# A change to a kernel

A Trainium2 kernel in Tile for eight cores. Each change is traced through the code before it is run; then its result is given, and at the end why.

## The inputs

From the reference program:

~~~python
kernel_name = 'mk_pixart_resid_d1_seqx_r4_f05788'
~~~

The reference program's inputs, by name, type and shape, before any split over the cores:

~~~text
x: bfloat16 [2, 1024, 256]
cond_1024: bfloat16 [2, 256]
ctx_1024: bfloat16 [2, 154, 256]
L0_xcond_q_mu: bfloat16 [1, 1, 256]
L0_xcond_q_logsig: bfloat16 [1, 1, 256]
L0_xcond_lnkv_g: bfloat16 [256]
L0_xcond_lnkv_b: bfloat16 [256]
L0_xcond_lnq_g: bfloat16 [256]
L0_xcond_lnq_b: bfloat16 [256]
L0_xcond_lnm_g: bfloat16 [256]
L0_xcond_lnm_b: bfloat16 [256]
L0_xcond_lnp_g: bfloat16 [256]
L0_xcond_lnp_b: bfloat16 [256]
L0_xcond_wk: bfloat16 [256, 256]
L0_xcond_bk: bfloat16 [256]
L0_xcond_wv: bfloat16 [256, 256]
L0_xcond_bv: bfloat16 [256]
L0_xcond_wq: bfloat16 [256, 256]
L0_xcond_bq: bfloat16 [256]
L0_xcond_wu: bfloat16 [256, 256]
L0_xcond_bu: bfloat16 [256]
L0_xcond_w1: bfloat16 [256, 256]
L0_xcond_b1: bfloat16 [256]
L0_xcond_w2: bfloat16 [256, 256]
L0_xcond_b2: bfloat16 [256]
L0_ffn_gate_w: bfloat16 [32, 256]
L0_ffn_gate_bias: bfloat16 [32]
L0_ffn_w_gate: bfloat16 [32, 128, 256]
L0_ffn_w_up: bfloat16 [32, 128, 256]
L0_ffn_w_down: bfloat16 [32, 256, 128]
L0_ffn_sh_gate: bfloat16 [256, 256]
L0_ffn_sh_up: bfloat16 [256, 256]
L0_ffn_sh_down: bfloat16 [256, 256]
~~~

## The kernel

This version passes the check below. Lines that stand in the diff are not repeated here, as marked.

~~~python
import numpy as np
import concourse.bass as bass
from concourse import mybir
from concourse.masks import make_identity
BF = mybir.dt.bfloat16
F32 = mybir.dt.float32
FR = mybir.dt.float32r
AF = mybir.ActivationFunctionType
OP = mybir.AluOpType
AX = mybir.AxisListType
ALL = [list(range(8))]
NP = 77
LNEXP, GELU = "natural_log_exp_and_others", "gelu_and_others"
def input_shard_spec():
    e = ("core_a", "core_b", "hbm")
    return {
        "x": ("core_a", ("core_b", "hbm"), None),
        "cond_1024": ("core_a", None),
        "ctx_1024": ("core_a", None, None),
        "L0_ffn_w_gate": (e, None, None),
        "L0_ffn_w_up": (e, None, None),
        "L0_ffn_w_down": (e, None, None),
    }
def kernel(tc, ins, outs):
    nc = tc.nc
    V, A, G, T, S = nc.vector, nc.scalar, nc.gpsimd, nc.tensor, nc.sync
    out = outs[0]
    X = lambda n: ins["L0_xcond_" + n].ap()
    W = lambda n: ins["L0_ffn_" + n].ap()
    with tc.sbuf_pool(name="per", bufs=1) as P, tc.sbuf_pool(name="wk", bufs=2) as K, \
            tc.psum_pool(name="ps", bufs=2) as Q:
        every = [P.tile([128, 8, 768], BF, name=f"every{e}") for e in range(4)]
        stx = [P.tile([128, 8, 4], F32, name=f"stx{t}") for t in range(3)]
# ... lines 34 to 80 stand in the diff
    for c in range(2):
# ... lines 82 to 87 stand in the diff
    mat(S, "shg", W("sh_gate"))
# ... lines 89 to 106 stand in the diff
    V.memset(mhalf[:], -0.5)
    epst = P.tile([128, 1], F32, name="epst")
    V.memset(epst[:], 1e-5)
# ... lines 110 to 115 stand in the diff
    def rsq(src, np_, name, scale=1.0):
        n = src.shape[1]
        l = K.tile([128, n], F32, name=name + "l")
        r = K.tile([128, n], F32, name=name + "r")
# ... lines 120 to 268 stand in the diff
            T.transpose(tp[:, b * 128:(b + 1) * 128], wnat[:, e, b * 128:(b + 1) * 128], idb[:])
        return tp
    def expert_out(e, tp):
        mine = P.tile([128, 768], BF, name=f"mine{e}")
        A.copy(out=mine[:], in_=tp[:])
        cc.remote_dma_broadcast_einops(every[e][:], mine[:], remote_sem=cc.sems[e], repeat="R p f -> S p R f")
        cc.wait_inc(cc.sems[e], 16, acquire=[every[e][:]])
    def shared_in(i):
        tp = bank("O", [128, 2, 256], BF)
        for c in range(2):
            for o in range(2):
                T.transpose(tp[:, c, o * 128:(o + 1) * 128], raw[["shg", "shu", "shd"][i]][:, o, c * 128:(c + 1) * 128],
                            idb[:])
        return tp
    def shared_out(i, tp):
        A.copy(out=sh[:, i], in_=tp[:])
    def gate_in():
        gps = bank("O", [128, 2, 32], BF)
        for c in range(2):
            T.transpose(gps[:, c], gwn[:, c * 128:(c + 1) * 128], idb[:32, :32])
        return gps
    def warm(n):
# ... lines 291 to 324 stand in the diff
            nm = K.tile([NP, 2], F32, name="nm")
            for m in range(2):
                V.tensor_tensor_reduce(out=ls[:, m], in0=lg[m][:], in1=Rb[:NP], scale=1.0, scalar=-3.0e38,
                                       op0=OP.mult, op1=OP.max, accum_out=nm[:, m:m + 1])
                V.tensor_scalar(out=st[:NP, m:m + 1], in0=nm[:, m:m + 1], scalar1=-1.0, scalar2=None, op0=OP.mult)
                A.activation(out=e[:, m], in_=ls[:, m], func=AF.Exp, bias=st[:NP, m:m + 1], scale=1.0,
                             accum_out=st[:NP, 2 + m:3 + m])
            cc.remote_dma_broadcast_einops(stx[t][:], st[:], remote_sem=cc.sems[4 + t], repeat="R p f -> S p R f")
            cc.wait_inc(cc.sems[4 + t], 16, acquire=[stx[t][:]])
# ... lines 334 to 342 stand in the diff
                nms.append((n_, mvs[j]))
            if t == 2:
                shared_out(0, ti[0])
            else:
                expert_out(2 * t, ti[0])
            grp = stx[t][:NP, bass.ds(off, 4), :]
            d = K.tile([NP, 2, 4], F32, name="d")
            for c in range(2):
                V.tensor_scalar(out=d[:, c], in0=grp[:, :, c], scalar1=st[:NP, c:c + 1], scalar2=-80.0,
                                op0=OP.subtract, op1=OP.max)
            w = K.tile([NP, 2, 4], F32, name="w")
            A.activation(out=w[:], in_=d[:], func=AF.Exp, scale=-1.0)
            if t == 2:
                shared_out(1, ti[1])
                t2 = shared_in(2)
                shared_out(2, t2)
                t3 = gate_in()
                A.copy(out=gwT[:], in_=t3[:])
            else:
                expert_out(2 * t + 1, ti[1])
            ws = K.tile([NP, 2, 4], F32, name="ws")
            Ss = K.tile([NP, 2], F32, name="Ss")
            for c in range(2):
                V.scalar_tensor_tensor(out=ws[:, c], in0=w[:, c], scalar=1.0, in1=grp[:, :, 2 + c],
                                       op0=OP.mult, op1=OP.mult, accum_out=Ss[:, c:c + 1])
            V.reciprocal(out=Ss[:], in_=Ss[:])
            fVU = K.tile([NP, 2, 258], FR, name="fVU")
            for m in range(2):
                V.tensor_scalar(out=fVU[:, m], in0=VU[:, m], scalar1=Ss[:, m:m + 1], scalar2=None, op0=OP.mult)
            A.preload_act_table_set(GELU)
            for j in J:
                for m in range(2):
                    T.matmul(up[j][:], lhsT=e[:, m, j * 128:(j + 1) * 128], rhs=fVU[:, m], start=False, stop=(m == 1))
            sn, np_, gT = [], [], []
            for j in J:
                rd = K.tile([128, 1], F32, name=f"rd{j}")
                V.reciprocal(out=rd[:], in_=up[j][:, 256:257])
                q = K.tile([128, 256], F32, name=f"sn{j}")
                V.scalar_tensor_tensor(out=q[:], in0=up[j][:, 0:256], scalar=rd[:], in1=s[j][:], op0=OP.mult,
                                       op1=OP.add)
                sn.append(q)
                np_.append(flip(bank, T, q, idf))
            rms = []
            warm(2)
            for j in J:
                jk = K.tile([128, 256], F32, name=f"jk{j}")
                m2 = K.tile([128, 1], F32, name=f"m2{j}")
                A.activation(out=jk[:], in_=sn[j][:], func=AF.Square, bias=nms[j][0][:], scale=1.0, accum_out=m2[:])
                v2 = K.tile([128, 1], F32, name=f"v2{j}")
                G.tensor_scalar(out=v2[:], in0=m2[:], scalar1=1.0 / 256, scalar2=1e-5, op0=OP.mult, op1=OP.add)
                rm = K.tile([128, 1], F32, name=f"rm{j}")
                G.tensor_tensor(out=rm[:], in0=v2[:], in1=mhalf[:], op=OP.pow)
                rms.append(rm)
            op = []
            nT = K.tile([128, 2, 256], FR, name="nT")
            for j in J:
                V.tensor_copy(out=nT[:, :, j * 128:(j + 1) * 128], in_=np_[j][:])
            hp = [bank("B", [128, 256]) for o in range(2)]
            rp = bank("O", [128, 2, 128])
            Rm = K.tile([128, 256], F32, name="Rm")
            for o in range(2):
                for c in range(2):
                    T.matmul(hp[o][:], lhsT=w1g[:, c, o * 128:(o + 1) * 128], rhs=nT[:, c],
                             start=(c == 0), stop=(c == 1))
                if o == 0:
                    for j in J:
                        T.transpose(rp[:, j], rms[j][:, 0:1].to_broadcast([128, 128]), idf[:])
            warm(2)
            A.copy(out=Rm[:], in_=rp[:].rearrange("p j k -> p (j k)"))
            for o in range(2):
                hh = K.tile([128, 256], F32, name="hh")
                V.tensor_tensor(out=hh[:], in0=hp[o][:], in1=Rm[:], op=OP.mult)
                gT.append(K.tile([128, 256], FR, name=f"gT{o}"))
# ... lines 416 to 422 stand in the diff
                for j in J:
                    T.matmul(op[j][:], lhsT=gT[c][:, j * 128:(j + 1) * 128], rhs=w2c[:, c], start=False, stop=(c == 1))
            warm(7)
            for j in J:
                s3.append(K.tile([128, 256], F32, name=f"s3{j}"))
                V.scalar_tensor_tensor(out=s3[j][:], in0=sn[j][:], scalar=nms[j][1][:, 0:1], in1=op[j][:],
                                       op0=OP.subtract, op1=OP.add)
                a.append(K.tile([128, 256], F32, name=f"a{j}"))
                G.tensor_tensor(out=a[j][:], in0=s3[j][:], in1=gp_b[:], op=OP.mult)
            mv3.append(mstat(s3[0][:], "lp0"))
            m3 = K.tile([128, 1], F32, name="m3")
            jk = K.tile([128, 256], F32, name="jk1")
            A.activation(out=jk[:], in_=s3[1][:], func=AF.Square, accum_out=m3[:])
            r3.append(rsq(mv3[0][:, 1:2], 128, "lp0"))
            r3.append(rsq(m3[:], 128, "lp1", scale=1.0 / 256))
            for j in J:
# ... lines 439 to 453 stand in the diff
        for c in range(2):
            T.transpose(tp[:, c], h[:, c * 128:(c + 1) * 128], idf[:])
        hi = P.tile([128, 2, 128], BF, name=f"hi{j}")
        lo = P.tile([128, 2, 128], BF, name=f"lo{j}")
        A.copy(out=hi[:], in_=tp[:])
        V.tensor_tensor(out=lo[:], in0=tp[:], in1=hi[:], op=OP.subtract)
        hTs.append((hi, lo))
    A.preload_act_table(AF.Silu)
    for j in J:
        rl = bank("B", [128, 32])
        for i, a in enumerate(hTs[j]):
            for c in range(2):
                T.matmul(rl[:], lhsT=a[:, c], rhs=gwT[:, c], start=(i + c == 0), stop=(i + c == 2))
        combs.append(route(K, P, V, A, rl, gb_b, tie, j))
    for j in J:
        hT, cb = hTs[j][0], combs[j]
        o = bank("O", [128, 256])
        gps = bank("A", [128, 2, 128])
        ups = bank("B", [128, 2, 128])
        for w_, ps in ((0, gps), (1, ups)):
            for q in range(2):
                for c in range(2):
                    T.matmul(ps[:, q], lhsT=sh[:, w_, c, q * 128:(q + 1) * 128], rhs=hT[:, c],
                             start=(c == 0), stop=(c == 1))
        sg = K.tile([128, 2, 128], BF, name="ssg")
        A.activation(out=sg[:], in_=gps[:], func=AF.Silu)
        ac = K.tile([128, 2, 128], BF, name="sac")
        V.tensor_tensor(out=ac[:], in0=ups[:], in1=sg[:], op=OP.mult)
        for q in range(2):
            T.matmul(o[:], lhsT=ac[:, q], rhs=sh[:, 2, q], start=(q == 0), stop=False)
        for b in range(8):
            ex = [(el, r) for el in range(4) for r in range(8)][b * 4:b * 4 + 4]
            cps = bank("C", [128, 4, 128])
            gps = bank("A", [128, 4, 128])
            ups = bank("B", [128, 4, 128])
            for k, (el, r) in enumerate(ex):
                ee = r * 4 + el
                T.matmul(cps[:, k], lhsT=cb[:, ee:ee + 1].to_broadcast([128, 128]), rhs=idb[:],
                         start=True, stop=True)
            for ps, base in ((ups, 256), (gps, 0)):
                for k, (el, r) in enumerate(ex):
                    for c in range(2):
                        T.matmul(ps[:, k], lhsT=every[el][:, r, base + c * 128:base + (c + 1) * 128],
                                 rhs=hT[:, c], start=(c == 0), stop=(c == 1))
            sg = K.tile([128, 4, 128], BF, name="sg")
            cs = K.tile([128, 4, 128], BF, name="cs")
            uc = K.tile([128, 4, 128], BF, name="uc")
            ac = K.tile([128, 4, 128], BF, name="ac")
            A.copy(out=cs[:], in_=cps[:])
            V.tensor_tensor(out=uc[:], in0=ups[:], in1=cs[:], op=OP.mult)
            A.activation(out=sg[:], in_=gps[:], func=AF.Silu)
            V.tensor_tensor(out=ac[:], in0=uc[:], in1=sg[:], op=OP.mult)
            for k, (el, r) in enumerate(ex):
                T.matmul(o[:], lhsT=ac[:, k], rhs=every[el][:, r, 512:768], start=False, stop=(b == 7 and k == 3))
        y = P.tile([128, 256], BF, name=f"y{j}")
        V.tensor_tensor(out=y[:], in0=o[:], in1=x2[j][:], op=OP.add)
        cc.remote_dma_broadcast_einops(yall[j][:], y[:], remote_sem=cc.sems[7 + j], repeat="R p f -> S p R f")
        cc.wait_inc(cc.sems[7 + j], 16, acquire=[yall[j][:]])
        S.dma_start(
            out=out[:, :, :].flatten_outer_dims().rearrange("(r p j) d -> p r j d", p=128, j=2)[:, :, j, :],
            in_=yall[j][:])
def flip(bank, T, z, idf):
    tp = bank("A", [128, 2, 128])
    for c in range(2):
        T.transpose(tp[:, c], z[:, c * 128:(c + 1) * 128], idf[:])
    return tp
def spread(bank, T, r, idf):
    rp = bank("O", [128, 128])
    T.transpose(rp[:], r[:, 0:1].to_broadcast([128, 128]), idf[:])
    return rp
def route(K, P, V, A, rl, gb_b, tie, j):
    th = K.tile([128, 32], F32, name="th")
    A.activation(out=th[:], in_=rl[:], func=AF.Tanh, scale=0.5)
    sc = K.tile([128, 32], F32, name="sc")
    V.tensor_scalar(out=sc[:], in0=th[:], scalar1=0.5, scalar2=0.5, op0=OP.mult, op1=OP.add)
    sb = K.tile([128, 8, 2, 2], F32, name="sb")
    V.tensor_tensor(out=sb[:].rearrange("p a b c -> p (a b c)"), in0=sc[:], in1=gb_b[:], op=OP.add)
    m = K.tile([128, 8, 2], F32, name="gm")
    sm = K.tile([128, 8, 2], F32, name="gsm")
    V.tensor_tensor(out=m[:], in0=sb[:, :, :, 0], in1=sb[:, :, :, 1], op=OP.max)
    V.tensor_tensor(out=sm[:], in0=sb[:, :, :, 0], in1=sb[:, :, :, 1], op=OP.add)
    g1 = K.tile([128, 8], F32, name="g1")
    g2 = K.tile([128, 8], F32, name="g2")
    V.tensor_tensor(out=g1[:], in0=m[:, :, 0], in1=m[:, :, 1], op=OP.add)
    V.tensor_tensor(out=g2[:], in0=sm[:, :, 0], in1=sm[:, :, 1], op=OP.max)
    V.tensor_tensor(out=g1[:], in0=g1[:], in1=g2[:], op=OP.max)
    t8 = K.tile([128, 8], F32, name="t8")
    V.max(out=t8[:], in_=g1[:])
    mk = K.tile([128, 8, 4], F32, name="mk")
    V.scalar_tensor_tensor(out=mk[:], in0=g1[:].unsqueeze(2).to_broadcast([128, 8, 4]), scalar=t8[:, 3:4],
                           in1=sb[:].rearrange("p a b c -> p a (b c)"), op0=OP.is_ge, op1=OP.mult)
    mf = mk[:].rearrange("p a b -> p (a b)")
    V.tensor_tensor(out=mf, in0=mf, in1=tie[:], op=OP.add)
    e8 = K.tile([128, 8], F32, name="e8")
    V.max(out=e8[:], in_=mf)
    w = K.tile([128, 32], F32, name="rw")
    sw = K.tile([128, 1], F32, name="sw")
    V.scalar_tensor_tensor(out=w[:], in0=mf, scalar=e8[:, 7:8], in1=sc[:], op0=OP.is_ge, op1=OP.mult,
                           accum_out=sw[:])
    V.tensor_scalar(out=sw[:], in0=sw[:], scalar1=1e-20, scalar2=None, op0=OP.add)
    V.reciprocal(out=sw[:], in_=sw[:])
    cb = P.tile([128, 32], BF, name=f"cb{j}")
    V.tensor_scalar(out=cb[:], in0=w[:], scalar1=sw[:], scalar2=2.5, op0=OP.mult, op1=OP.mult)
    return cb
~~~

## The check

Each version is built for the chip and then run in the instruction-level simulator with its race detector on. The run must end, and the outputs must be finite and agree with the reference within bounds. A version can fail by a data race, a semaphore race, a deadlock, NaN or inf, wrong values, a read of memory that it has not written, or a refusal by the build. The simulator fills memory that was never written with NaN and refuses most reads of bytes that still belong to an earlier tile. Tile gives a tile its slot at its first write; tiles of one tag take their slots in the order in which the code first writes them, while other ready work may be reordered; a deadlock over slots is found when the kernel is built.

## Change 1, to the kernel above

~~~diff
--- before.py
+++ after.py
@@ -34,47 +34,54 @@
         yall = [P.tile([128, 8, 256], BF, name=f"yall{j}") for j in range(2)]
         with tc.collective(replica_groups=ALL, sems=9,
                            shared_outs=[t[:] for t in every + stx + yall]) as cc:
-            with tc.manual_schedule(engines={mybir.EngineType.Activation}):
-                body(tc, nc, V, A, G, T, S, ins, out, X, W, P, K, Q, every, stx, yall, cc)
+            ET = mybir.EngineType
+            with tc.manual_schedule(engines={ET.Activation}):
+                with tc.manual_schedule(engines={ET.PE, ET.DVE}):
+                    r = body(tc, nc, V, A, G, T, S, ins, out, X, W, P, K, Q, every, stx, yall, cc)
+                ffn(tc, nc, V, A, G, T, S, out, P, K, every, yall, cc, *r)
 def body(tc, nc, V, A, G, T, S, ins, out, X, W, P, K, Q, every, stx, yall, cc):
     pid = V.partition_id()
     off = nc.s_assert_le((pid >> 2) << 2, 4)
     def bank(tag, shape, dt=F32):
         return Q.tile(shape, dt, tag=tag, name=tag)
+    raw = {}
+    def vec(eng, t, i, n):
+        eng.dma_start(out=t[i:i + 1, :], in_=X(n).unsqueeze(0))
+    def mat(eng, name, src):
+        t = P.tile([128, 2, 256], BF, name="raw_" + name)
+        eng.dma_start(out=t[:], in_=src.rearrange("(c p) j -> p c j", p=128))
+        raw[name] = t
+    def bcast(eng, name, src):
+        t = P.tile([128, src.shape[-1]], BF, name="bc_" + name)
+        eng.dma_start(out=t[:], in_=src.partition_broadcast(128))
+        return t
     ctx = P.tile([NP, 2, 256], BF, name="ctx")
     S.dma_start(out=ctx[:], in_=ins["ctx_1024"].ap()[0].rearrange("(p j) d -> p j d", j=2))
     x = P.tile([128, 2, 256], BF, name="x")
     A.dma_start(out=x[:], in_=ins["x"].ap()[0].rearrange("(p j) d -> p j d", j=2))
-    raw = {}
-    def mat(eng, name, src):
-        t = P.tile([128, 2, 256], BF, name="raw_" + name)
-        eng.dma_start(out=t[:], in_=src.rearrange("(c p) j -> p c j", p=128))
-        raw[name] = t
-    VA = ["lnkv_g", "lnkv_b", "bk", "lnq_g"]
-    VB = ["bv", "lnm_g", "lnm_b", "b1"]
-    vecs = [P.tile([4, 256], BF, name=f"vecs{i}") for i in range(2)]
-    for i, n in enumerate(VA):
-        G.dma_start(out=vecs[0][i:i + 1, :], in_=X(n).unsqueeze(0))
-    def bcast(eng, name, src):
-        t = P.tile([128, src.shape[-1]], BF, name="bc_" + name)
-        eng.dma_start(out=t[:], in_=src.partition_broadcast(128))
-        return t
+    VN = [["lnkv_g", "lnkv_b"], ["bk", "bv"], ["lnm_g", "lnm_b", "b1"]]
+    vecs = [P.tile([len(v), 256], BF, name=f"vecs{i}") for i, v in enumerate(VN)]
+    for i, n in enumerate(VN[0]):
+        vec(S, vecs[0], i, n)
+    ls_b = bcast(S, "ls", X("q_logsig")[0, 0])
     mat(S, "wk", X("wk"))
-    mat(A, "wq", X("wq"))
-    ls_b = bcast(S, "ls", X("q_logsig")[0, 0])
+    mat(S, "wq", X("wq"))
     mu_b = bcast(S, "mu", X("q_mu")[0, 0])
+    for i, n in enumerate(VN[1]):
+        vec(S, vecs[1], i, n)
+    lq_b = bcast(S, "lq", X("lnq_g"))
     mat(S, "wv", X("wv"))
     mat(S, "wu", X("wu"))
-    for i, n in enumerate(VB):
-        G.dma_start(out=vecs[1][i:i + 1, :], in_=X(n).unsqueeze(0))
+    idf = P.tile([128, 128], F32, name="idf")
+    make_identity(nc, idf[:])
+    for i, n in enumerate(VN[2]):
+        vec(G, vecs[2], i, n)
     rows = P.tile([1, 3, 256], BF, name="rows")
     G.dma_start(out=rows[:, 0], in_=X("bu").unsqueeze(0))
     G.dma_start(out=rows[:, 1], in_=X("b2").unsqueeze(0))
     G.dma_start(out=rows[:, 2], in_=ins["cond_1024"].ap())
     mat(S, "w1", X("w1"))
     mat(S, "w2", X("w2"))
-    gp_b = bcast(S, "gp", X("lnp_g"))
-    bp_b = bcast(S, "bp", X("lnp_b"))
     wnat = P.tile([128, 4, 768], BF, name="wnat")
     S.dma_start(out=wnat[:, :, 0:256], in_=W("w_gate").rearrange("e i h -> i e h"))
     S.dma_start(out=wnat[:, :, 256:512], in_=W("w_up").rearrange("e i h -> i e h"))
@@ -82,6 +89,8 @@
         S.dma_start(
             out=wnat[:, :, 512 + c * 128:640 + c * 128],
             in_=W("w_down")[:, c * 128:(c + 1) * 128, :].rearrange("e h i -> h e i"))
+    gp_b = bcast(S, "gp", X("lnp_g"))
+    bp_b = bcast(S, "bp", X("lnp_b"))
     gwn = P.tile([32, 256], BF, name="gwn")
     S.dma_start(out=gwn[:], in_=W("gate_w"))
     gb_b = bcast(S, "gb", W("gate_bias"))
@@ -89,18 +98,12 @@
     mat(S, "shu", W("sh_up"))
     mat(S, "shd", W("sh_down"))
     A.preload_act_table_set(LNEXP)
-    idb = P.tile([128, 128], BF, name="idb")
-    make_identity(nc, idb[:])
-    idf = P.tile([128, 128], F32, name="idf")
-    make_identity(nc, idf[:])
-    ones = P.tile([1, 128], BF, name="ones")
-    V.memset(ones[:], 1.0)
-    onesr = P.tile([1, 128], FR, name="onesr")
-    V.tensor_copy(out=onesr[:], in_=ones[:])
     one77 = P.tile([128, 128], F32, name="one77")
     V.memset(one77[:], 1.0)
-    one77r = P.tile([NP, 128], FR, name="one77r")
-    V.tensor_copy(out=one77r[:], in_=one77[:NP])
+    onesr = P.tile([1, 128], FR, name="onesr")
+    V.tensor_copy(out=onesr[:], in_=one77[:1])
+    eps77 = P.tile([NP, 128], FR, name="eps77")
+    V.tensor_scalar(out=eps77[:], in0=one77[:NP], scalar1=1e-8, scalar2=None, op0=OP.mult)
     mean_r = P.tile([128, 128], FR, name="mean_r")
     V.tensor_scalar(out=mean_r[:], in0=one77[:], scalar1=1.0 / 256, scalar2=None, op0=OP.mult)
     mhalf = P.tile([128, 1], F32, name="mhalf")
@@ -110,6 +113,11 @@
     stl = [P.tile([128, 4], F32, name=f"st{t}") for t in range(3)]
     for t in stl:
         V.memset(t[:], 0.0)
+    VU = P.tile([NP, 2, 258], FR, name="VU")
+    for m in range(2):
+        V.tensor_copy(out=VU[:, m, 256:258], in_=one77[:NP, 0:2])
+    idb = P.tile([128, 128], BF, name="idb")
+    V.tensor_copy(out=idb[:], in_=idf[:])
     tie = P.tile([128, 32], F32, name="tie")
     G.iota(tie[:], pattern=[[1, 32]], base=0, channel_multiplier=0, allow_small_or_imprecise_dtypes=True)
     G.tensor_scalar(out=tie[:], in0=tie[:], scalar1=-1e-30, scalar2=None, op0=OP.mult)
@@ -120,149 +128,170 @@
         A.activation(out=l[:np_], in_=src, func=AF.Ln, bias=epst[:np_], scale=scale)
         A.activation(out=r[:np_], in_=l[:np_], func=AF.Exp, scale=-0.5)
         return r
-    def stats(s, np_, name):
+    def bn(s, np_, name):
         st = K.tile([128, 6], F32, name=name + "st")
+        V.bn_stats(out=st[:np_], in_=s)
+        return st
+    def agg(st, np_, name):
         mv = K.tile([128, 2], F32, name=name + "mv")
-        V.bn_stats(out=st[:np_], in_=s)
         V.bn_aggr(out=mv[:np_], in_=st[:np_])
-        return mv, rsq(mv[:np_, 1:2], np_, name)
+        return mv
     def mstat(s, name):
-        st = K.tile([128, 6], F32, name=name + "st")
-        mv = K.tile([128, 2], F32, name=name + "mv")
-        V.bn_stats(out=st[:], in_=s)
-        V.bn_aggr(out=mv[:], in_=st[:])
-        return mv
-    def norm(dst, s, mean, r, np_):
-        V.tensor_scalar(out=dst, in0=s, scalar1=mean, scalar2=r[:np_], op0=OP.subtract, op1=OP.mult)
-    zc = [P.tile([NP, 256], F32, name=f"zc{j}") for j in range(2)]
-    for j in range(2):
-        mv, r = stats(ctx[:, j], NP, f"lc{j}")
-        norm(zc[j][:], ctx[:, j], mv[:NP, 0:1], r, NP)
+        return agg(bn(s, 128, name), 128, name)
+    J = range(2)
+    cst = [bn(ctx[:, j], NP, f"lc{j}") for j in J]
+    cmv = [agg(cst[j], NP, f"lc{j}") for j in J]
+    cr_ = [rsq(cmv[j][:NP, 1:2], NP, f"lc{j}") for j in J]
     E_b = P.tile([128, 256], F32, name="E_b")
     A.activation(out=E_b[:], in_=ls_b[:], func=AF.Exp)
+    xst = [bn(x[:, j], 128, f"lx{j}") for j in J]
+    zc = [P.tile([NP, 256], F32, name=f"zc{j}") for j in J]
+    for j in J:
+        V.tensor_scalar(out=zc[j][:], in0=ctx[:, j], scalar1=cmv[j][:NP, 0:1], scalar2=cr_[j][:NP],
+                        op0=OP.subtract, op1=OP.mult)
+    xmv = [agg(xst[j], 128, f"lx{j}") for j in J]
+    xr = [rsq(xmv[j][:, 1:2], 128, f"lx{j}") for j in J]
+    wr = {}
+    def conv(name):
+        t = P.tile([128, 2, 256], FR, name="r_" + name)
+        A.copy(out=t[:], in_=raw[name][:])
+        wr[name] = t
+    vcol = [P.tile([128, 2, len(v)], F32, name=f"vcol{i}") for i, v in enumerate(VN)]
+    def columns(i):
+        n = len(VN[i])
+        vps = bank("O", [128, 2, 4], BF)
+        for c in range(2):
+            T.transpose(vps[:, c, 0:n], vecs[i][:, c * 128:(c + 1) * 128], idb[:n, :n])
+        V.tensor_copy(out=vcol[i][:], in_=vps[:, :, 0:n])
+    def col(n, c):
+        i = [i for i in range(3) if n in VN[i]][0]
+        k = VN[i].index(n)
+        return vcol[i][:, c, k:k + 1]
+    columns(0)
+    N2 = 2 * NP
+    xps = [bank("B", [128, 2, NP]) for c in range(2)]
+    for c in range(2):
+        for j in J:
+            T.transpose(xps[c][:, j], zc[j][:, c * 128:(c + 1) * 128], idf[:NP, :NP])
+    a0 = []
+    for j in J:
+        a = K.tile([128, 256], F32, name=f"a{j}")
+        V.scalar_tensor_tensor(out=a[:], in0=x[:, j], scalar=xmv[j][:, 0:1], in1=E_b[:], op0=OP.subtract, op1=OP.mult)
+        a0.append(a)
+    conv("wk")
+    xinT = P.tile([128, 2, N2], FR, name="xinT")
+    V.tensor_scalar(out=xinT[:, 0], in0=xps[0][:].rearrange("p j n -> p (j n)"),
+                    scalar1=col("lnkv_g", 0), scalar2=col("lnkv_b", 0), op0=OP.mult, op1=OP.add)
+    A.activation(out=xinT[:, 1], in_=xps[1][:].rearrange("p j n -> p (j n)"), func=AF.Identity,
+                 scale=col("lnkv_g", 1), bias=col("lnkv_b", 1))
     s = [None, None]
-    for j in range(2):
-        mv, r = stats(x[:, j], 128, f"lx{j}")
-        a = K.tile([128, 256], F32, name=f"a{j}")
-        V.scalar_tensor_tensor(out=a[:], in0=x[:, j], scalar=mv[:, 0:1], in1=E_b[:], op0=OP.subtract, op1=OP.mult)
+    for j in J:
         s[j] = K.tile([128, 256], F32, name=f"s{j}")
-        V.scalar_tensor_tensor(out=s[j][:], in0=a[:], scalar=r[:], in1=mu_b[:], op0=OP.mult, op1=OP.add)
-    vcol = []
-    for i in range(2):
-        vps = bank("A", [128, 2, 4], BF)
-        t = P.tile([128, 2, 4], F32, name=f"vcol{i}")
-        for c in range(2):
-            T.transpose(vps[:, c], vecs[i][:, c * 128:(c + 1) * 128], idb[:4, :4])
-        V.tensor_copy(out=t[:], in_=vps[:])
-        vcol.append(t)
-    def col(n, c):
-        i = 0 if n in VA else 1
-        k = (VA if i == 0 else VB).index(n)
-        return vcol[i][:, c, k:k + 1]
-    lg16 = P.tile([128, 2], F32, name="lg16")
-    V.tensor_scalar(out=lg16[:], in0=vcol[0][:, :, 3], scalar1=16.0, scalar2=None, op0=OP.mult)
-    N2 = 2 * NP
-    xinT = P.tile([128, 2, N2], FR, name="xinT")
-    for c in range(2):
-        xps = bank("B", [128, 2, NP])
-        for j in range(2):
-            T.transpose(xps[:, j], zc[j][:, c * 128:(c + 1) * 128], idf[:NP, :NP])
-        V.tensor_scalar(out=xinT[:, c], in0=xps[:].rearrange("p j n -> p (j n)"),
-                        scalar1=col("lnkv_g", c), scalar2=col("lnkv_b", c), op0=OP.mult, op1=OP.add)
-    wr = {}
-    def conv(name, eng):
-        t = P.tile([128, 2, 256], FR, name="r_" + name)
-        if eng is A:
-            A.copy(out=t[:], in_=raw[name][:])
-        else:
-            eng.tensor_copy(out=t[:], in_=raw[name][:])
-        wr[name] = t
-    conv("wk", A)
+        V.scalar_tensor_tensor(out=s[j][:], in0=a0[j][:], scalar=xr[j][:], in1=mu_b[:], op0=OP.mult, op1=OP.add)
     wqp = bank("C", [128, 2, 256], BF)
     for c in range(2):
         for d in range(2):
             T.transpose(wqp[:, c, d * 128:(d + 1) * 128], raw["wq"][:, d, c * 128:(c + 1) * 128], idb[:])
+    columns(1)
+    kps = [bank("O", [128, N2]) for o in range(2)]
+    for o in range(2):
+        for c in range(2):
+            T.matmul(kps[o][:], lhsT=wr["wk"][:, c, o * 128:(o + 1) * 128], rhs=xinT[:, c],
+                     start=(c == 0), stop=(c == 1))
+    wqg = P.tile([128, 2, 256], F32, name="wqg")
+    wqs = P.tile([128, 2], F32, name="wqs")
     wqT = P.tile([128, 2, 256], FR, name="wqT")
-    A.copy(out=wqT[:], in_=wqp[:])
-    def proj(w, rhs, name, fin):
-        t = P.tile([128, 2, N2], FR, name=name)
-        for o in range(2):
-            ps = bank("A", [128, N2])
-            for c in range(2):
-                T.matmul(ps[:], lhsT=w[:, c, o * 128:(o + 1) * 128], rhs=rhs[:, c],
-                         start=(c == 0), stop=(c == 1))
-            fin(t[:, o], ps[:], o)
-        return t
-    addb = lambda n: (lambda d, s, o: V.tensor_scalar(out=d, in0=s, scalar1=col(n, o), scalar2=None, op0=OP.add))
-    kT = proj(wr["wk"], xinT, "kT", addb("bk"))
-    Au = P.tile([128, 2, N2], FR, name="Au")
+    for c in range(2):
+        V.tensor_tensor_reduce(out=wqg[:, c], in0=wqp[:, c], in1=lq_b[:], scale=16.0, scalar=0.0,
+                               op0=OP.mult, op1=OP.add, accum_out=wqs[:, c:c + 1])
+    V.tensor_scalar(out=wqs[:], in0=wqs[:], scalar1=-1.0 / 256, scalar2=None, op0=OP.mult)
+    for c in range(2):
+        A.activation(out=wqT[:, c], in_=wqg[:, c], func=AF.Identity, bias=wqs[:, c:c + 1], scale=1.0)
+    kT = P.tile([128, 2, N2], FR, name="kT")
+    A.activation(out=kT[:, 0], in_=kps[0][:], func=AF.Identity, bias=col("bk", 0), scale=1.0)
+    V.tensor_scalar(out=kT[:, 1], in0=kps[1][:], scalar1=col("bk", 1), scalar2=None, op0=OP.add)
+    class Stage:
+        pass
+    def stage_a(logits):
+        g = Stage()
+        g.Rb = K.tile([128, 256], F32, name="Rb")
+        g.sT = [K.tile([128, 2, 128], FR, name=f"sT{j}") for j in J]
+        g.mvs = [mstat(s[j][:], f"lq{j}") for j in J]
+        sp = [flip(bank, T, s[j], idf) for j in J]
+        rr = []
+        for j in J:
+            A.copy(out=g.sT[j][:], in_=sp[j][:])
+            rr.append(rsq(g.mvs[j][:, 1:2], 128, f"lq{j}"))
+        rp = []
+        logits(g, [(0, 0), (0, 1)])
+        rp.append(spread(bank, T, rr[0], idf))
+        logits(g, [(1, 0)])
+        rp.append(spread(bank, T, rr[1], idf))
+        logits(g, [(1, 1)])
+        for j in J:
+            A.copy(out=g.Rb[:, j * 128:(j + 1) * 128], in_=rp[j][:])
+        return g
+    ga = stage_a(lambda g, l: None)
+    conv("wv")
+    Am = P.tile([128, 2, N2], FR, name="Am")
+    aps = [bank("C", [128, N2]) for o in range(2)]
     for o in range(2):
-        ps = bank("A", [128, N2])
-        for c in range(2):
-            T.matmul(ps[:], lhsT=wqT[:, c, o * 128:(o + 1) * 128], rhs=kT[:, c], start=(c == 0), stop=(c == 1))
-        V.tensor_scalar(out=Au[:, o], in0=ps[:], scalar1=lg16[:, o:o + 1], scalar2=None, op0=OP.mult)
-    mps = bank("B", [128, N2])
-    for c in range(2):
-        T.matmul(mps[:], lhsT=mean_r[:], rhs=Au[:, c], start=(c == 0), stop=(c == 1))
-    Am = P.tile([128, 2, N2], FR, name="Am")
-    for o in range(2):
-        V.tensor_tensor(out=Am[:, o], in0=Au[:, o], in1=mps[:], op=OP.subtract)
-    VU = P.tile([NP, 2, 258], F32, name="VU")
-    eVU = P.tile([NP, 2, 258], FR, name="eVU")
-    G.memset(VU[:, :, 256:258], 1.0)
+        for c in range(2):
+            T.matmul(aps[o][:], lhsT=wqT[:, c, o * 128:(o + 1) * 128], rhs=kT[:, c], start=(c == 0), stop=(c == 1))
+    V.tensor_copy(out=Am[:, 0], in_=aps[0][:])
+    A.copy(out=Am[:, 1], in_=aps[1][:])
+    def center(dst, src, np_, name, eng):
+        mv = agg(bn(src, np_, name), np_, name)
+        eng.tensor_scalar(out=dst, in0=src, scalar1=mv[:np_, 0:1], scalar2=None, op0=OP.subtract)
     w1g = P.tile([128, 2, 256], FR, name="w1g")
     b1p = P.tile([128, 2], F32, name="b1p")
+    wuc = P.tile([128, 2, 256], FR, name="wuc")
     w2c = P.tile([128, 2, 256], FR, name="w2c")
-    crow = P.tile([1, 256], FR, name="crow")
+    crow = P.tile([1, 2, 256], FR, name="crow")
     def prep_values():
-        conv("wv", G)
-        conv("wu", G)
-        vT = proj(wr["wv"], xinT, "vT", addb("bv"))
+        for c in range(2):
+            center(wuc[:, c], raw["wu"][:, c], 128, f"wu{c}", V)
+        cr = P.tile([1, 2, 256], F32, name="cr")
+        V.tensor_tensor(out=cr[:, 1], in0=rows[:, 1], in1=rows[:, 2], op=OP.add)
+        center(crow[:, 0], rows[:, 0], 1, "cr0", V)
+        center(crow[:, 1], cr[:, 1], 1, "cr1", V)
+        vT = P.tile([128, 2, N2], FR, name="vT")
+        vps = [bank("C", [128, N2]) for o in range(2)]
+        for o in range(2):
+            for c in range(2):
+                T.matmul(vps[o][:], lhsT=wr["wv"][:, c, o * 128:(o + 1) * 128], rhs=xinT[:, c],
+                         start=(c == 0), stop=(c == 1))
+        for o in range(2):
+            A.activation(out=vT[:, o], in_=vps[o][:], func=AF.Identity, bias=col("bv", o), scale=1.0)
         for m in range(2):
             ps = bank("O", [NP, 256])
-            T.matmul(ps[:], lhsT=ones[:, :NP], rhs=rows[:, 0], start=True, stop=False)
-            for c in range(2):
-                T.matmul(ps[:], lhsT=vT[:, c, m * NP:(m + 1) * NP], rhs=wr["wu"][:, c], start=False, stop=(c == 1))
-            st = K.tile([128, 6], F32, name="vst")
-            mv = K.tile([128, 2], F32, name="vmv")
-            V.bn_stats(out=st[:NP], in_=ps[:])
-            V.bn_aggr(out=mv[:NP], in_=st[:NP])
-            V.tensor_scalar(out=VU[:, m, 0:256], in0=ps[:], scalar1=mv[:NP, 0:1], scalar2=None, op0=OP.subtract)
-            G.tensor_scalar(out=eVU[:, m], in0=VU[:, m], scalar1=1e-8, scalar2=None, op0=OP.mult)
+            T.matmul(ps[:], lhsT=onesr[:, :NP], rhs=crow[:, 0], start=True, stop=False)
+            for c in range(2):
+                T.matmul(ps[:], lhsT=vT[:, c, m * NP:(m + 1) * NP], rhs=wuc[:, c], start=False, stop=(c == 1))
+            A.copy(out=VU[:, m, 0:256], in_=ps[:])
     def prep_mlp():
+        for c in range(2):
+            center(w2c[:, c], raw["w2"][:, c], 128, f"w2{c}", V)
+        columns(2)
         w1u = P.tile([128, 2, 256], FR, name="w1u")
         for c in range(2):
-            G.tensor_scalar(out=w1u[:, c], in0=raw["w1"][:, c], scalar1=col("lnm_g", c), scalar2=None, op0=OP.mult)
+            A.activation(out=w1u[:, c], in_=raw["w1"][:, c], func=AF.Copy, scale=col("lnm_g", c))
         mp = bank("O", [128, 256])
         for c in range(2):
             T.matmul(mp[:], lhsT=mean_r[:], rhs=w1u[:, c], start=(c == 0), stop=(c == 1))
         for c in range(2):
             V.tensor_tensor(out=w1g[:, c], in0=w1u[:, c], in1=mp[:], op=OP.subtract)
         lmb = P.tile([128, 2], BF, name="lmb")
-        V.tensor_copy(out=lmb[:], in_=vcol[1][:, :, 2])
+        V.tensor_copy(out=lmb[:], in_=vcol[2][:, :, 1])
         bps = bank("O", [128, 2])
         for o in range(2):
             for c in range(2):
                 T.matmul(bps[:, o:o + 1], lhsT=raw["w1"][:, c, o * 128:(o + 1) * 128], rhs=lmb[:, c:c + 1],
                          start=(c == 0), stop=(c == 1))
-        V.tensor_tensor(out=b1p[:], in0=bps[:], in1=vcol[1][:, :, 3], op=OP.add)
-        for c in range(2):
-            st = K.tile([128, 6], F32, name="vst")
-            mv = K.tile([128, 2], F32, name="vmv")
-            V.bn_stats(out=st[:], in_=raw["w2"][:, c])
-            V.bn_aggr(out=mv[:], in_=st[:])
-            G.tensor_scalar(out=w2c[:, c], in0=raw["w2"][:, c], scalar1=mv[:, 0:1], scalar2=None, op0=OP.subtract)
-        cr = P.tile([1, 256], F32, name="cr")
-        G.tensor_tensor(out=cr[:], in0=rows[:, 1], in1=rows[:, 2], op=OP.add)
-        st = K.tile([128, 6], F32, name="vst")
-        mv = K.tile([128, 2], F32, name="vmv")
-        V.bn_stats(out=st[:1], in_=cr[:])
-        V.bn_aggr(out=mv[:1], in_=st[:1])
-        G.tensor_scalar(out=crow[:], in0=cr[:], scalar1=mv[:1, 0:1], scalar2=None, op0=OP.subtract)
+        V.tensor_tensor(out=b1p[:], in0=bps[:], in1=vcol[2][:, :, 2], op=OP.add)
     sh = P.tile([128, 3, 2, 256], BF, name="sh")
     gwT = P.tile([128, 2, 32], BF, name="gwT")
     Bx = [P.tile([128, 256], F32, name=f"Bx{j}") for j in range(2)]
-    J = range(2)
     def expert_in(e):
         tp = bank("O", [128, 768], BF)
         for b in range(6):
@@ -291,34 +320,25 @@
         ps = bank("A", [128, 512])
         for _ in range(n):
             T.matmul(ps[:], lhsT=idb[:], rhs=raw["wk"][:].rearrange("p c j -> p (c j)"), start=True, stop=True)
-    prep_values()
-    prep_mlp()
-    for j in J:
-        G.tensor_tensor(out=Bx[j][:], in0=x[:, j], in1=bp_b[:], op=OP.add)
     def attention():
         for t in range(3):
             nms = []
-            Rb = K.tile([128, 256], F32, name="Rb")
-            sT = [K.tile([128, 2, 128], FR, name=f"sT{j}") for j in J]
             lg = [bank("B", [NP, 256]) for m in range(2)]
-            def logits(j, m):
-                for c in range(2):
-                    T.matmul(lg[m][:, j * 128:(j + 1) * 128], lhsT=Am[:, c, m * NP:(m + 1) * NP], rhs=sT[j][:, c],
-                             start=(c == 0), stop=(c == 1))
-            mvs = [mstat(s[j][:], f"lq{j}") for j in J]
-            sp = [flip(bank, T, s[j], idf) for j in J]
-            rr = []
-            for j in J:
-                A.copy(out=sT[j][:], in_=sp[j][:])
-                rr.append(rsq(mvs[j][:, 1:2], 128, f"lq{j}"))
-            for m in range(2):
-                logits(0, m)
-            rp = [spread(bank, T, rr[0], idf)]
-            logits(1, 0)
-            rp.append(spread(bank, T, rr[1], idf))
-            logits(1, 1)
-            for j in J:
-                A.copy(out=Rb[:, j * 128:(j + 1) * 128], in_=rp[j][:])
+            def logits(g, l):
+                for j, m in l:
+                    for c in range(2):
+                        T.matmul(lg[m][:, j * 128:(j + 1) * 128], lhsT=Am[:, c, m * NP:(m + 1) * NP],
+                                 rhs=g.sT[j][:, c], start=(c == 0), stop=(c == 1))
+            if t == 0:
+                g, _ = ga, logits(ga, [(0, 0), (1, 0), (0, 1), (1, 1)])
+            else:
+                g = stage_a(logits)
+            Rb, mvs = g.Rb, g.mvs
+            if t == 0:
+                prep_values()
+            elif t == 1:
+                for j in J:
+                    G.tensor_tensor(out=Bx[j][:], in0=x[:, j], in1=bp_b[:], op=OP.add)
             st = stl[t]
             e = K.tile([NP, 2, 256], FR, name="e")
             ls = K.tile([NP, 2, 256], F32, name="ls")
@@ -334,9 +354,12 @@
             up = [bank("C", [128, 258]) for j in J]
             for j in J:
                 for m in range(2):
-                    T.matmul(up[j][:], lhsT=one77r[:], rhs=eVU[:, m], start=(m == 0), stop=False)
+                    T.matmul(up[j][:], lhsT=eps77[:], rhs=VU[:, m], start=(m == 0), stop=False)
             ti = [expert_in(2 * t), expert_in(2 * t + 1)] if t < 2 else [shared_in(0), shared_in(1)]
-            warm(6)
+            if t == 0:
+                prep_mlp()
+            else:
+                warm(6)
             for j in J:
                 n_ = K.tile([128, 1], F32, name=f"nms{j}")
                 V.tensor_scalar(out=n_[:], in0=mvs[j][:, 0:1], scalar1=-1.0, scalar2=None, op0=OP.mult)
@@ -416,7 +439,7 @@
                 A.activation(out=gT[o][:], in_=hh[:], func=AF.Gelu, bias=b1p[:, o:o + 1], scale=1.0)
             for j in J:
                 op.append(bank("C", [128, 256]))
-                T.matmul(op[j][:], lhsT=onesr[:], rhs=crow[:], start=True, stop=False)
+                T.matmul(op[j][:], lhsT=onesr[:], rhs=crow[:, 1], start=True, stop=False)
             A.preload_act_table_set(LNEXP)
             s3, mv3, r3, a = [], [], [], []
             for c in range(2):
@@ -439,15 +462,17 @@
                 s[j] = K.tile([128, 256], F32, name=f"s{j}")
                 V.scalar_tensor_tensor(out=s[j][:], in0=a[j][:], scalar=r3[j][:], in1=(bp_b if t < 2 else Bx[j])[:],
                                        op0=OP.mult, op1=OP.add)
-    ET = mybir.EngineType
-    with tc.manual_schedule(engines={ET.PE, ET.DVE}):
-        attention()
+    attention()
+    return s, idf, idb, gb_b, tie, sh, gwT, rsq, agg, bn, bank
+def ffn(tc, nc, V, A, G, T, S, out, P, K, every, yall, cc, s, idf, idb, gb_b, tie, sh, gwT, rsq, agg, bn, bank):
+    J = range(2)
     x2 = s
     hTs, combs, hs = [], [], []
     for j in J:
-        mv, r = stats(x2[j][:], 128, f"lh{j}")
+        mv = agg(bn(x2[j][:], 128, f"lh{j}"), 128, f"lh{j}")
+        r = rsq(mv[:, 1:2], 128, f"lh{j}")
         h = K.tile([128, 256], F32, name=f"z{j}")
-        norm(h[:], x2[j][:], mv[:, 0:1], r, 128)
+        V.tensor_scalar(out=h[:], in0=x2[j][:], scalar1=mv[:, 0:1], scalar2=r[:], op0=OP.subtract, op1=OP.mult)
         hs.append(h)
     for j, h in enumerate(hs):
         tp = bank("A", [128, 2, 128])
~~~

### Trace

1. Hunks in order.
 - The scheduling contexts now nest Activation around {PE, DVE}, with `body` inside both and the new `ffn` inside the outer one only.
 - The loads are reordered into `vecs` tiles of 2, 2 and 3 rows, and `lq_b` is added.
 - The constants become `eps77`, an FR `VU` with its ones columns, and `idb` copied from `idf`.
 - The statistics helpers are split into `bn`, `agg` and `center`.
 - The front part is rewritten: `columns`, `xps` (tag B), `wqp` (C), `kps` (O), `stage_a` (A, O) and `aps` (C).
 - `prep_values` uses C and O; `prep_mlp` uses O three times.
 - In the loop, `prep_values()` now sits in t=0 after the logits, and `prep_mlp()` sits in t=0 after the two `expert_in` calls, where `warm(6)` stood.
 - `crow` gains an index, and `ffn` takes its names as arguments.

2. Does centring `wqT` replace the old `Am` mean? `wqp` holds the output feature on the partition and the input feature i along 256. `in1=lq_b[:]` and `scale=16.0` give 16·wq·g, and `wqs` times `-1.0 / 256` is minus the mean over i. The old code subtracted the mean over i after the product with `kT`; that is linear, so the values agree. The input pair is one PSUM tensor and one SBUF tensor, which VectorE may take.

3. Do the value rows agree? `wuc` subtracts each row's mean over the output columns and `crow[:, 0]` is the centred `bu`, so `VU` comes out centred. `eps77` at 1e-8 times `VU` equals ones times the old `eVU`. Columns 256:258 are written by `V.tensor_copy(out=VU[:, m, 256:258], ...)` before any read. `crow[:, 1]` takes b2+cond from `cr[:, 1]`; `cr[:, 0]` is never written and never read.

4. Does the odd count in `columns(2)` harm anything? n=3 with 2-byte elements. The Trainium skill's PSUM page says a PE transpose of 2-byte elements writes pairs, and a last slot without a partner is paired with zero. The zero falls on index 3 of the same c, and `vps[:, :, 0:n]` does not read it. Each c starts at a multiple of 8 bytes, so the pairs are aligned words.

5. Tag O by hand, two slots, in first-write order.
 - O1: `columns(0)`, released by a DVE copy.
 - O2: `columns(1)`, released by a DVE copy.
 - O3, O4: `kps[0]`, released by ACT (`kT[:, 0]`), and `kps[1]`, released by DVE.
 - O5, O6: the two `spread` tiles, released by the ACT copies into `g.Rb`.
 - O7, O8: `ps` in `prep_values`, released by `A.copy(out=VU[:, m, 0:256], in_=ps[:])`.
 Every release up to here precedes in the code the first write that needs it, on its own engine. O1 to O8 close.

6. Tags A, B and C up to the same point. C1 is `wqp`, freed by the DVE reductions; C2, C3 are `aps`, freed by the two `Am` copies; C4, C5 are `vps` of `vT`, freed by ACT; C6, C7 are `up`. B1, B2 are `xps`; B3, B4 are `lg`. A1, A2 are the flips, freed by `A.copy(out=g.sT[j][:], ...)`. Each releasing line stands before the next claimant.

7. Continue tag O in t=0. `ti = [expert_in(2 * t), expert_in(2 * t + 1)]` makes two tiles with `tp = bank("O", [128, 768], BF)`: O9 and O10, 1536 bytes, one bank each. They reuse the slots of O7 and O8, freed by the `VU` copies. The only reader of each is `A.copy(out=mine[:], in_=tp[:])` in `expert_out`, so that copy must run before the slot is free.

8. The next statement is `if t == 0: prep_mlp()`. Its first O tile is in `columns(2)`: `vps = bank("O", [128, 2, 4], BF)`, which is O11. Both slots are held by O9 and O10. Its first write, `T.transpose(vps[:, c, 0:n], ...)`, must therefore wait for the `mine0` copy at the earliest.

9. Where is that copy on ACT? `expert_out(2 * t, ti[0])` comes after the `nms` loop, hence after all of `prep_mlp()`. Inside `prep_mlp`, ACT has `A.activation(out=w1u[:, c], in_=raw["w1"][:, c], func=AF.Copy, scale=col("lnm_g", c))`. `col("lnm_g", c)` is a slice of `vcol[2]`, written by `V.tensor_copy(out=vcol[i][:], in_=vps[:, :, 0:n])` in `columns(2)`, which reads O11.

10. With ACT held to code order the chain is:
 - the `w1u` activation waits for the DVE copy into `vcol[2]`;
 - that copy waits for the PE transposes into O11;
 - those wait for the slot of O9 (or O10);
 - that slot waits for `A.copy` into `mine0`;
 - that copy stands behind the `w1u` activation on ACT.
 The cycle is closed. In the earlier order `prep_mlp()` ran before `attention()`, with no expert tile live, and its scaling of `w1` was a `G.tensor_scalar`, not an ACT instruction.

11. Could something break the cycle? Moving the `mine0` copy ahead on ACT would, but `with tc.manual_schedule(engines={ET.Activation}):` encloses the whole of `body`. Whether the inner context for PE and DVE adds to the outer set or replaces it is not printed; the nesting reads as adding, since `ffn` keeps Activation alone. Another slot would also break it, but `tc.psum_pool(name="ps", bufs=2)` with tags A, B, C and O already takes all eight banks. Even past `columns(2)`, `mp` and `bps` would claim O12 and O13.

12. Remaining places. For t=1 and t=2 the code runs `warm(6)` on tag A, so no O tile is claimed while `ti` lives, apart from t=2, where `shared_out(0, ti[0])` and `shared_out(1, ti[1])` precede `shared_in(2)`. `ffn` receives every helper local to `body` that it calls, `bank` and `rsq` included. The semaphore indices 0 to 8 are unchanged. None of these adds an earlier failure.

13. Weighing. The arithmetic changes hold by linearity, and no unwritten read was met. The fault met first is the slot cycle on tag O in t=0, with ACT's code order against the late `expert_out`. It does not depend on timing and should be found while the kernel is built. The residual doubt is the meaning of the nested contexts. The forecast is a deadlock.

Verdict before the run: it deadlocks (chance of passing: 9 in 100).

### Result

The version deadlocked.

~~~text
concourse.bass_interp.DeadlockException: Deadlock detected!
Tile O_454 (needed by I-455, InstMatmult from kernel.py::164) is waiting for a slot of tag 'O' (without tag= or offset=, a tile's tag is its name) of pool 'ps' (bufs=2); all of that tag's slots are held by O_430, O_437.
If the tiles on a line above must be live at the same time, raise bufs= for their tag or give some of them another tag.
Core 0, ins I-456, InstMatmult from kernel.py::164 deadlocked waiting for instruction I-455, InstMatmult from kernel.py::164 to start in instruction I-456
Core 0, ins I-457, InstTensorCopy from kernel.py::165 deadlocked waiting for instruction I-455, InstMatmult from kernel.py::164 to complete in instruction I-457
Core 0, ins I-457, InstTensorCopy from kernel.py::165 deadlocked waiting for instruction I-456, InstMatmult from kernel.py::164 to complete in instruction I-457
Core 0, ins I-459, InstActivation from kernel.py::278 deadlocked waiting for instruction I-457, InstTensorCopy from kernel.py::165 to complete in instruction I-459
Core 0, ins I-460, InstActivation from kernel.py::278 deadlocked waiting for instruction I-457, InstTensorCopy from kernel.py::165 to complete in instruction I-460
Core 0, ins I-460, InstActivation from kernel.py::278 deadlocked waiting for instruction I-459, InstActivation from kernel.py::278 to start in instruction I-460
Core 0, ins I-462, InstMatmult from kernel.py::281 deadlocked waiting for instruction I-459, InstActivation from kernel.py::278 to complete in instruction I-462
Core 0, ins I-462, InstMatmult from kernel.py::281 deadlocked waiting for instruction I-456, InstMatmult from kernel.py::164 to start in instruction I-462
Core 0, ins I-462, InstMatmult from kernel.py::281 deadlocked waiting for instruction I-455, InstMatmult from kernel.py::164 to start in instruction I-462
Core 0, ins I-463, InstMatmult from kernel.py::281 deadlocked waiting for instruction I-460, InstActivation from 
~~~

## Trying a fix

Step 10 found this cycle. O_454 is the `vps` of `columns(2)`, first written by I-455; O_430 and O_437 are the two `expert_in` tiles, and I-459 is the first `w1u` activation. A repair must claim and release the O tiles of `prep_mlp()` before `ti` is built.

~~~diff
--- before.py
+++ after.py
@@ -356,8 +356,8 @@
                 for m in range(2):
                     T.matmul(up[j][:], lhsT=eps77[:], rhs=VU[:, m], start=(m == 0), stop=False)
-            ti = [expert_in(2 * t), expert_in(2 * t + 1)] if t < 2 else [shared_in(0), shared_in(1)]
             if t == 0:
                 prep_mlp()
-            else:
+            ti = [expert_in(2 * t), expert_in(2 * t + 1)] if t < 2 else [shared_in(0), shared_in(1)]
+            if t > 0:
                 warm(6)
             for j in J:
~~~

The `VU` copies free both slots for `columns(2)` and `mp`. `bps` follows the `vcol[2]` copy, and the two expert tiles follow the reads of `mp` and `bps` on DVE. Each release stands before the next claim, so tag O closes with two slots and no bank is added. The open groups in `up` are on tag C, which `prep_mlp` does not touch. The remaining risk is a fault in the rewritten arithmetic that the deadlock hid. Chance of passing: 81 in 100.

The patched version passed the check.

The pass confirms that the slot cycle on tag `O` is gone and that no further fault stood behind it for this check; the patched version was not run on a chip. The patch cures the fault. In t=0 the expert transposes now stand behind `prep_mlp()` on PE. "A repair must claim and release" is too strong: both `expert_out` calls could instead be placed before `prep_mlp()`, which no run tested.

## Why change 1 failed

The deciding rule comes from the code and the message: with two slots per tag, a third live tile needs the reader of an earlier one to run first. Here each such reader, a `mine` copy, stands on the ordered Activation engine behind an instruction that needs the third tile's data. Before the change `prep_mlp()` ran ahead of `attention()`, with no expert tile live.

On a chip. The build stops while the instructions are being ordered, so no program exists and nothing reaches a chip.

The trace in hindsight. The forecast was right. Steps 7 to 10 decided it, and they hold.

Step 11 rested on a reading that the inner context adds to the outer Activation one. The message supports it: I-460 waits for I-459 to start, though the two activations write separate slices `w1u[:, c]` and neither reads the other's result, so ACT order was held. The slot count is confirmed by `bufs=2` in the message. The pass of the patched version shows no failure at the remaining places of steps 2 to 6 and 12 under this check.

To carry over. When a helper is moved between a tile's producer and its reader, count the slots of each tag it claims, and see whether the reader that frees a slot stands, on an engine held to code order, behind an instruction that needs the helper's own tile.
